# Earlier, per-pair reload of the post-convolution tokens into t0, and the matching wait of the attention residual

A Trainium2 kernel in raw Bass, reviewed for correctness before it was run.

## The reference

~~~python
import numpy as np
import jax
import jax.numpy as jnp
def _softmax(x, axis=-1):
    return jax.nn.softmax(x, axis=axis)
def _gelu(x):
    return jax.nn.gelu(x, approximate=True)
def _silu(x):
    return jax.nn.silu(x)
def _sigmoid(x):
    return jax.nn.sigmoid(x)
def _layernorm(x, axis=-1, eps=1e-05):
    m = jnp.mean(x, axis=axis, keepdims=True)
    v = jnp.var(x, axis=axis, keepdims=True)
    return (x - m) / jnp.sqrt(v + eps)
def _scatter_add(tgt, idx, src, axis=0):
    return tgt.at[idx].add(src)
def _segment_sum(src, seg, n):
    return jax.ops.segment_sum(src, seg, n)
kernel_name = 'mk_conv_attn_hybrid_d2_conv_nchw128_r4_a0959e'
def setup_inputs(seed: int=0):
    np.random.seed(seed)
    _w = jnp.asarray
    def _rec_inputs():
        import jax
        import jax.numpy as jnp
        _gk = jax.random.key(seed)
        x = -0.0002422 + 1 * jax.random.normal(jax.random.fold_in(_gk, 1), (32, 32, 16, 25), jnp.float32)
        return x
    x = _rec_inputs()
    def _L0_conv_setup():
        import jax, jax.numpy as jnp
        import numpy as np
        B, CIN, COUT, T, V = (32, 32, 32, 16, 25)
        CB = COUT // 4
        K = 5
        EPS = 1e-05
        def _bn(x, p):
            g, b, m, v = (p[0], p[1], p[2], p[3])
            s = g / jnp.sqrt(v + EPS)
            return x * s[None, :, None, None] + (b - m * s)[None, :, None, None]
        def _c1x1(x, W):
            return jnp.einsum('oc,bctv->botv', W, x)
        def _tconv(x, W, d):
            return jax.lax.conv_general_dilated(x, W[:, :, :, None], window_strides=(1, 1), padding=((2 * d, 2 * d), (0, 0)), rhs_dilation=(d, 1), dimension_numbers=('NCHW', 'OIHW', 'NCHW'))
        key = jax.random.key(seed)
        ks = iter(jax.random.split(key, 40))
        def adj(k):
            r = jax.random.uniform(k, (V, V))
            a = jnp.minimum(((r < 0.12) | (r.T < 0.12)).astype(jnp.float32) + jnp.eye(V, dtype=jnp.float32), 1.0)
            return a / jnp.maximum(a.sum(axis=1, keepdims=True), 1e-06)
        def bnp(k, c):
            k1, k2, k3, k4 = jax.random.split(k, 4)
            return jnp.stack([1.0 + 0.1 * jax.random.normal(k1, (c,)), 0.1 * jax.random.normal(k2, (c,)), 0.1 * jax.random.normal(k3, (c,)), jax.random.uniform(k4, (c,), minval=0.5, maxval=1.5)])
        def w(k, shape, fan_in):
            return jax.random.normal(k, shape) * (1.0 / np.sqrt(fan_in))
        inp = {'x': jax.random.normal(next(ks), (B, CIN, T, V), dtype=jnp.float32), 'A_learned': jax.random.normal(next(ks), (V, V), dtype=jnp.float32), 'A_flat': adj(next(ks)), 'A_intra': adj(next(ks)), 'A_inter': adj(next(ks)), 'Wgc': w(next(ks), (COUT, CIN), CIN), 'bn_gc': bnp(next(ks), COUT), 'Wb1': w(next(ks), (CB, COUT), COUT), 'bn_b1': bnp(next(ks), CB), 'Wt1': w(next(ks), (CB, CB, K), CB * K), 'bn_t1': bnp(next(ks), CB), 'Wb2': w(next(ks), (CB, COUT), COUT), 'bn_b2': bnp(next(ks), CB), 'Wt2': w(next(ks), (CB, CB, K), CB * K), 'bn_t2': bnp(next(ks), CB), 'Wb3': w(next(ks), (CB, COUT), COUT), 'bn_b3': bnp(next(ks), CB), 'bn_p3': bnp(next(ks), CB), 'Wb4': w(next(ks), (CB, COUT), COUT), 'bn_b4': bnp(next(ks), CB)}
        return inp
    _L0_conv_all = _L0_conv_setup()
    _L0_conv_in = {k: v for k, v in _L0_conv_all.items() if k in ('A_learned', 'A_flat', 'A_intra', 'A_inter', 'Wgc', 'bn_gc', 'Wb1', 'bn_b1', 'Wt1', 'bn_t1', 'Wb2', 'bn_b2', 'Wt2', 'bn_t2', 'Wb3', 'bn_b3', 'bn_p3', 'Wb4', 'bn_b4')}
    del _L0_conv_all
    def _L1_attn_setup():
        import jax, jax.numpy as jnp
        import numpy as np
        EMBED_DIM = 32
        GAMMA = 1.0
        B, S = (4, 1024)
        key = jax.random.key(seed)
        ks = jax.random.split(key, 6)
        return {'inputs': jax.random.normal(ks[0], (B, S, EMBED_DIM), dtype=jnp.float32), 'rotation_params': jax.random.normal(ks[1], (EMBED_DIM * EMBED_DIM,), dtype=jnp.float32), 'entangle_params': jax.random.normal(ks[2], (EMBED_DIM * EMBED_DIM,), dtype=jnp.float32), 'Wq': jax.random.normal(ks[3], (EMBED_DIM, EMBED_DIM), dtype=jnp.float32) / np.sqrt(EMBED_DIM), 'Wk': jax.random.normal(ks[4], (EMBED_DIM, EMBED_DIM), dtype=jnp.float32) / np.sqrt(EMBED_DIM), 'Wv': jax.random.normal(ks[5], (EMBED_DIM, EMBED_DIM), dtype=jnp.float32) / np.sqrt(EMBED_DIM)}
    _L1_attn_all = _L1_attn_setup()
    _L1_attn_in = {k: v for k, v in _L1_attn_all.items() if k in ('rotation_params', 'entangle_params', 'Wq', 'Wk', 'Wv')}
    del _L1_attn_all
    def _L1_ffn_setup():
        import jax, jax.numpy as jnp
        import numpy as np
        BN_EPS = 1e-05
        key = jax.random.key(seed)
        k1, k2, k3 = jax.random.split(key, 3)
        B, T, I, H = (16, 512, 32, 32)
        x = jax.random.normal(k1, (B, T, I), dtype=jnp.float32)
        W = jax.random.normal(k2, (H, I), dtype=jnp.float32) * (1.0 / np.sqrt(I))
        V = jnp.linalg.qr(jax.random.normal(k3, (H, H), dtype=jnp.float32))[0]
        gamma = jnp.ones((H,), dtype=jnp.float32)
        beta = jnp.zeros((H,), dtype=jnp.float32)
        return {'x': x, 'W': W, 'V': V, 'gamma': gamma, 'beta': beta}
    _L1_ffn_all = _L1_ffn_setup()
    _L1_ffn_in = {k: v for k, v in _L1_ffn_all.items() if k in ('W', 'V', 'gamma', 'beta')}
    del _L1_ffn_all
    return {'x': x, 'L0_conv_A_learned': _L0_conv_in['A_learned'], 'L0_conv_A_flat': _L0_conv_in['A_flat'], 'L0_conv_A_intra': _L0_conv_in['A_intra'], 'L0_conv_A_inter': _L0_conv_in['A_inter'], 'L0_conv_Wgc': _L0_conv_in['Wgc'], 'L0_conv_bn_gc': _L0_conv_in['bn_gc'], 'L0_conv_Wb1': _L0_conv_in['Wb1'], 'L0_conv_bn_b1': _L0_conv_in['bn_b1'], 'L0_conv_Wt1': _L0_conv_in['Wt1'], 'L0_conv_bn_t1': _L0_conv_in['bn_t1'], 'L0_conv_Wb2': _L0_conv_in['Wb2'], 'L0_conv_bn_b2': _L0_conv_in['bn_b2'], 'L0_conv_Wt2': _L0_conv_in['Wt2'], 'L0_conv_bn_t2': _L0_conv_in['bn_t2'], 'L0_conv_Wb3': _L0_conv_in['Wb3'], 'L0_conv_bn_b3': _L0_conv_in['bn_b3'], 'L0_conv_bn_p3': _L0_conv_in['bn_p3'], 'L0_conv_Wb4': _L0_conv_in['Wb4'], 'L0_conv_bn_b4': _L0_conv_in['bn_b4'], 'L1_attn_rotation_params': _L1_attn_in['rotation_params'], 'L1_attn_entangle_params': _L1_attn_in['entangle_params'], 'L1_attn_Wq': _L1_attn_in['Wq'], 'L1_attn_Wk': _L1_attn_in['Wk'], 'L1_attn_Wv': _L1_attn_in['Wv'], 'L1_ffn_W': _L1_ffn_in['W'], 'L1_ffn_V': _L1_ffn_in['V'], 'L1_ffn_gamma': _L1_ffn_in['gamma'], 'L1_ffn_beta': _L1_ffn_in['beta']}
def reference(x, L0_conv_A_learned, L0_conv_A_flat, L0_conv_A_intra, L0_conv_A_inter, L0_conv_Wgc, L0_conv_bn_gc, L0_conv_Wb1, L0_conv_bn_b1, L0_conv_Wt1, L0_conv_bn_t1, L0_conv_Wb2, L0_conv_bn_b2, L0_conv_Wt2, L0_conv_bn_t2, L0_conv_Wb3, L0_conv_bn_b3, L0_conv_bn_p3, L0_conv_Wb4, L0_conv_bn_b4, L1_attn_rotation_params, L1_attn_entangle_params, L1_attn_Wq, L1_attn_Wk, L1_attn_Wv, L1_ffn_W, L1_ffn_V, L1_ffn_gamma, L1_ffn_beta):
    import jax
    import jax.numpy as jnp
    def _L0_conv_ref(x, A_learned, A_flat, A_intra, A_inter, Wgc, bn_gc, Wb1, bn_b1, Wt1, bn_t1, Wb2, bn_b2, Wt2, bn_t2, Wb3, bn_b3, bn_p3, Wb4, bn_b4):
        import jax, jax.numpy as jnp
        import numpy as np
        B, CIN, COUT, T, V = (32, 32, 32, 16, 25)
        CB = COUT // 4
        K = 5
        EPS = 1e-05
        def _bn(x, p):
            g, b, m, v = (p[0], p[1], p[2], p[3])
            s = g / jnp.sqrt(v + EPS)
            return x * s[None, :, None, None] + (b - m * s)[None, :, None, None]
        def _c1x1(x, W):
            return jnp.einsum('oc,bctv->botv', W, x)
        def _tconv(x, W, d):
            return jax.lax.conv_general_dilated(x, W[:, :, :, None], window_strides=(1, 1), padding=((2 * d, 2 * d), (0, 0)), rhs_dilation=(d, 1), dimension_numbers=('NCHW', 'OIHW', 'NCHW'))
        res = x
        h = CIN // 2
        x = jnp.concatenate([x[:, :h], jnp.einsum('bctv,vw->bctw', x[:, h:], A_flat)], axis=1)
        x = jnp.concatenate([jnp.einsum('bctv,vw->bctw', x[:, :h], A_intra), jnp.einsum('bctv,vw->bctw', x[:, h:], A_inter)], axis=1)
        Al = jnp.abs(A_learned)
        d = jnp.maximum(Al.sum(axis=1), 1e-06) ** (-0.5)
        An = d[:, None] * Al * d[None, :]
        x_agg = jnp.einsum('bctv,vw->bctw', x, An)
        y = jax.nn.relu(_bn(_c1x1(x + x_agg, Wgc), bn_gc))
        b1 = _bn(_tconv(jax.nn.relu(_bn(_c1x1(y, Wb1), bn_b1)), Wt1, 1), bn_t1)
        b2 = _bn(_tconv(jax.nn.relu(_bn(_c1x1(y, Wb2), bn_b2)), Wt2, 2), bn_t2)
        p = jax.nn.relu(_bn(_c1x1(y, Wb3), bn_b3))
        p = jax.lax.reduce_window(p, -jnp.inf, jax.lax.max, (1, 1, 3, 1), (1, 1, 1, 1), ((0, 0), (0, 0), (1, 1), (0, 0)))
        b3 = _bn(p, bn_p3)
        b4 = _bn(_c1x1(y, Wb4), bn_b4)
        out = jnp.concatenate([b1, b2, b3, b4], axis=1)
        return jax.nn.relu(out + res)
    def _L1_attn_ref(inputs, rotation_params, entangle_params, Wq, Wk, Wv):
        import jax, jax.numpy as jnp
        import numpy as np
        EMBED_DIM = 32
        GAMMA = 1.0
        B, S = (4, 1024)
        D = EMBED_DIM
        rot = rotation_params.reshape(D, -1)
        ent = entangle_params.reshape(D, -1)
        rotated = jnp.einsum('bsd,de->bse', inputs, rot)
        entangled = jnp.einsum('bsd,de->bse', inputs, ent)
        Q = jnp.einsum('bsd,ed->bse', rotated, Wq)
        K = jnp.einsum('bsd,ed->bse', entangled, Wk)
        V = jnp.einsum('bsd,ed->bse', inputs, Wv)
        q2 = jnp.sum(Q * Q, axis=-1)
        k2 = jnp.sum(K * K, axis=-1)
        qk = jnp.einsum('bqd,bkd->bqk', Q, K)
        dist2 = q2[:, :, None] + k2[:, None, :] - 2.0 * qk
        scores = jnp.exp(-GAMMA * dist2)
        attn = jax.nn.softmax(scores, axis=-1)
        return jnp.einsum('bqk,bkd->bqd', attn, V)
    def _L1_ffn_ref(x, W, V, gamma, beta):
        import jax, jax.numpy as jnp
        import numpy as np
        BN_EPS = 1e-05
        B, T, H = (x.shape[0], x.shape[1], W.shape[0])
        Wx = jnp.einsum('bti,hi->bth', x, W)
        flat = Wx.reshape(B * T, H)
        mean = jnp.mean(flat, axis=0)
        var = jnp.var(flat, axis=0)
        Wx = ((flat - mean) * jax.lax.rsqrt(var + BN_EPS) * gamma + beta).reshape(B, T, H)
        Vt = V.T
        def step(yt, wx_t):
            yt = jax.nn.sigmoid(wx_t + yt @ Vt)
            return (yt, yt)
        y0 = jnp.zeros((B, H), dtype=Wx.dtype)
        _, ys = jax.lax.scan(step, y0, jnp.swapaxes(Wx, 0, 1))
        return jnp.swapaxes(ys, 0, 1)
    def _gn(v, G=32, eps=1e-05):
        B_, C_, H_, W_ = v.shape
        g = v.reshape(B_, G, C_ // G, H_, W_)
        m = jnp.mean(g, axis=(2, 3, 4), keepdims=True)
        s = jnp.var(g, axis=(2, 3, 4), keepdims=True)
        return ((g - m) / jnp.sqrt(s + eps)).reshape(v.shape)
    def _ln_c(v, eps=1e-06):
        m = jnp.mean(v, axis=1, keepdims=True)
        s = jnp.var(v, axis=1, keepdims=True)
        return (v - m) / jnp.sqrt(s + eps)
    def _ln_t(v, eps=1e-05):
        m = jnp.mean(v, axis=-1, keepdims=True)
        s = jnp.var(v, axis=-1, keepdims=True)
        return (v - m) / jnp.sqrt(s + eps)
    def _to_tokens(v):
        B_, C_, H_, W_ = v.shape
        return v.reshape(B_, C_, H_ * W_).transpose(0, 2, 1)
    def _from_tokens(t, like):
        B_, C_, H_, W_ = like.shape
        return t.transpose(0, 2, 1).reshape(B_, C_, H_, W_)
    x = _L0_conv_ref(x, L0_conv_A_learned, L0_conv_A_flat, L0_conv_A_intra, L0_conv_A_inter, L0_conv_Wgc, L0_conv_bn_gc, L0_conv_Wb1, L0_conv_bn_b1, L0_conv_Wt1, L0_conv_bn_t1, L0_conv_Wb2, L0_conv_bn_b2, L0_conv_Wt2, L0_conv_bn_t2, L0_conv_Wb3, L0_conv_bn_b3, L0_conv_bn_p3, L0_conv_Wb4, L0_conv_bn_b4)
    t = _to_tokens(x)
    t = t + _L1_attn_ref(_ln_t(t), L1_attn_rotation_params, L1_attn_entangle_params, L1_attn_Wq, L1_attn_Wk, L1_attn_Wv)
    t = t + _L1_ffn_ref(_ln_t(t), L1_ffn_W, L1_ffn_V, L1_ffn_gamma, L1_ffn_beta)
    x = _from_tokens(t, x)
    return x
_drawn_inputs = setup_inputs
def setup_inputs(seed=0):
    import zlib
    import numpy as np
    out = dict(_drawn_inputs(seed))
    spreads = {'L1_ffn_gamma': (1.0, 0.587), 'L1_ffn_beta': (0.0, 0.549)}
    factors = {}
    for name, (base, spread) in spreads.items():
        noise = np.random.default_rng([zlib.crc32(name.encode()), seed]).standard_normal(out[name].shape)
        drawn = base * np.exp(spread * noise) if base else spread * noise
        out[name] = jnp.asarray(drawn.astype(out[name].dtype))
    for name, factor in factors.items():
        out[name] = (out[name] * factor).astype(out[name].dtype)
    return out
~~~

## The kernel before

This version passed the check below.

Parts that the change does not touch are left out, as marked.

~~~python
from contextlib import ExitStack
import numpy as np
import concourse.bass as bass
from concourse import mybir
F32 = mybir.dt.float32
BF16 = mybir.dt.bfloat16
I32 = mybir.dt.int32
ALU = mybir.AluOpType
ACT = mybir.ActivationFunctionType
B, C, T, V = 32, 32, 16, 25
N = T * V
NB = 4
G = B // NB
PAIRS = G // 2
P = NB * C
BR, CB, K = 4, C // 4, 5
CH = C // 2
TT, MT = 4, 100
OUTER = (-2, -1, 1, 2)
PAD = 4 * V
EPS = 1e-5
L = 10
NC = N // L
UNROLL = 5
BANKS = (0, 1, 2, 3, 1)
COLS = G * NC
HALF = COLS // 2
FULL = N // P
TAIL = N - FULL * P
TILES = NB * FULL + 1
UNITS = (TILES + 1) // 2
ADDS = NB * (FULL - 1)
PROB = TILES * N
RB = 8
TWO_ONES = float(np.frombuffer(np.uint32(0x3F803F80).tobytes(), np.float32)[0])
ARENA = 12600
MEET = (2.0 ** -18) ** 2
COLUMNS = {}
# ... lines 39 to 43 left out
LATE_W = _place(0, ("center", P), ("mean", P), ("wT", P), ("w", P), ("vT", P), ("avg4", P), ("tail_ones", P),
                ("mix", P), ("branch", P), ("taps", 2 * C), ("center_b", P), ("middle", P), ("rotT", P), ("wqT", P), ("entT", P),
                ("wkT", P), ("wvT", P), ("sel", C))
ALL_W = _place(LATE_W, ("al", MT), ("alT", MT), ("intraT", MT), ("interT", MT), ("flatT", MT), ("ident", P),
               ("bn_g", 3), ("bn_b", 3), ("bn_m", 3), ("bn_v", 3), ("keep", 3), ("pass", 3), ("not_first", 1),
               ("third", 1), ("gamma", 1), ("beta", 1), ("eps", 1), ("ones", C))
def build(nc, x_tok, x, consts, out):
    with ExitStack() as ctx:
        def sb(name, shape, dt=F32):
            return ctx.enter_context(nc.sbuf_tensor(name, shape, dt))
        def sem(name):
            return ctx.enter_context(nc.semaphore(name))
# ... lines 56 to 74 left out
        ps = ctx.enter_context(nc.psum_tensor("ps", [P, 8, 512], F32))
# ... lines 76 to 80 left out
        def piece(width, dt=F32):
            a = arena[:, cut[0]:cut[0] + width]
            cut[0] += width
            return a if dt == F32 else a.bitcast(dt)
        xks = piece(2 * TT * P).rearrange("p (g n) -> p g n", g=2)
        xk = [xks[:, h, :] for h in range(2)]
# ... lines 87 to 108 left out
        dka, dqa, dkb, dqb = (nc.dram_tensor(name, [G, P, n * N], BF16, kind="Internal").ap()
                              for name, n in (("dka", 4), ("dqa", 4), ("dkb", 2), ("dqb", 2)))
        dt = nc.dram_tensor("dt", [PAIRS, P, 2 * N], F32, kind="Internal").ap()
        de = nc.dram_tensor("de", [PAIRS, P, N], BF16, kind="Internal").ap()
        def col(n, w=1, rows=P):
            return small[0:rows, n:n + w]
        rowsum, dmax, dln, dcol = (col(n, 1, MT) for n in range(4))
        bn_ln, bn_r, bn_s, bn_ms, bn_h = (col(4 + 3 * n, 3) for n in range(5))
        bn_s2, bn_h2 = col(19, 3), col(22, 3)
        mv, mm, tot, m2, vv, lnv, rsv, scl, msc, shf, okc = (
            col(25, 2), col(27, 2), col(29, 2), *(col(n) for n in range(31, 39)))
        S_GC, S_Z, S_POST = 0, 1, 2
        K_AT, Q_AT = (0, 1, 2), (1, 2, 0)
        t_stored, t_in = (sem(n) for n in ("t_stored", "t_in"))
        early_in, late_in, x_tok_in, x_in, one_rows, e_stored, out_done = (
            sem(n) for n in ("early_in", "late_in", "x_tok_in", "x_in", "one_rows",
                             "e_stored", "out_done"))
        kq_stored = [sem("kq_stored0"), sem("kq_stored1")]
        operands_in = [sem("operands_in0"), sem("operands_in1")]
        zeroed, abs_done, dve_c, act_c, pe_c, mlo_ready, prep_done = (
            sem(n) for n in ("zeroed", "abs_done", "dve_c", "act_c", "pe_c", "mlo_ready", "prep_done"))
        (v_mixed, y0_ready, mixed, y_ready, branched, zp_ready, mx_ready, u_ready, u_act, pooled, tapped, ts_ready,
         t0_ready) = (
            sem(n) for n in ("v_mixed", "y0_ready", "mixed", "y_ready", "branched", "zp_ready", "mx_ready",
                             "u_ready", "u_act", "pooled", "tapped", "ts_ready", "t0_ready"))
        (centered, sq_ready, var_done, ln_ready, rstd_ready, xl_ready, kq_done, k1_ready, q1_ready, rk_ready,
         rq_ready, seconds, parts_ready, v_done, v_ready, e_done, es_ready, e_step, e_ready) = (
            sem(n) for n in ("centered", "sq_ready", "var_done", "ln_ready", "rstd_ready", "xl_ready", "kq_done",
                             "k1_ready", "q1_ready", "rk_ready", "rq_ready", "seconds", "parts_ready", "v_done",
                             "v_ready", "e_done", "es_ready", "e_step", "e_ready"))
        (s_done, e1_done, p_ready, part_sum, psum_used, sums_done, vb_ready, pv_done, rden_ready, nrm_ready,
         t1_ready) = (
            sem(n) for n in ("s_done", "e1_done", "p_ready", "part_sum", "psum_used", "sums_done", "vb_ready",
                             "pv_done", "rden_ready", "nrm_ready", "t1_ready"))
        centered2, sq2_ready, var2_done, ln2_ready, rs2_ready, xl2_ready, wx_done, stat_ready = (
            sem(n) for n in ("centered2", "sq2_ready", "var2_done", "ln2_ready", "rs2_ready", "xl2_ready",
                             "wx_done", "stat_ready"))
        bn_c, bn_pe, bn_act, wsc_ready, start_ok, cmp_c, cmp_pe, flag_ok, added = (
            sem(n) for n in ("bn_c", "bn_pe", "bn_act", "wsc_ready", "start_ok", "cmp_c", "cmp_pe", "flag_ok",
                             "added"))
        pre = [sem("pre0"), sem("pre1")]
        y_ok = [sem("y_ok0"), sem("y_ok1")]
        CREDIT = 2
        CREDIT1 = 1
        CREDIT_DMA = 16
        OUT_G = 2
        def by_step(t, s):
            return t[:, :, :].rearrange("p g (c s) -> p s (g c)", s=L)[:, bass.ds(s, 1), :].rearrange("p o n -> p (o n)")
        NORM_BANKS = (6, 7)
        LAST_BANKS = {G - 3: NORM_BANKS, G - 2: (6, 1), G - 1: (2, 3)}
        def apart(eng):
            eng.wait_ge(early_in, 16)
        def tiles(u):
            return 2 * u, min(2 * u + 2, TILES)
        def slot(par, u):
            return (par * UNITS + u) % 2
        ACT_TAPS = (2, 3)
        pre_t = outs
        def tap_input(par, j, k):
            o = PAD + V * OUTER[k] * (j + 1)
            return tap_in[par][j][C * k:C * k + C, :], zp[par][C * j:C * j + C, o:o + N]
        def at(t, g):
            return t[:, bass.ds(g, 1), :].rearrange("p o n -> p (o n)")
        block = ctx.enter_context(nc.Block())
        @block.sync
        def _(sp):
            sp.dma_start(cst[:, LATE_W:], consts[:, LATE_W:]).then_inc(early_in, 16)
            def load_tokens(i):
                sp.dma_start(xks[0:MT], x_tok[2 * i:2 * i + 2].rearrange("g p n -> p g n")).then_inc(x_tok_in, 16)
            def store(i):
                for par in range(2):
                    g = 2 * i + par
                    sp.wait_ge(parts_ready, 2 * g + 2)
                    kpp, qpp = kp[par], qp[par]
                    for scratch, lo, hi, part in (
                            (dka, 0, 2, kpp[:, 0:1].to_broadcast([P, 2, N])),
                            (dka, 2, 4, kpp[:, 1:2].to_broadcast([P, 2, N])),
                            (dqa, 0, 2, qpp[:, 1:3]), (dqa, 2, 4, qpp[:, 1:3]),
                            (dkb, 0, 2, kpp[:, 0:3:2]),
                            (dqb, 0, 2, qpp[:, 0:2])):
                        sp.dma_start(scratch[bass.ds(g, 1), :, N * lo:N * hi].rearrange("o p (s n) -> (o p) s n", n=N),
                                     part).then_inc(kq_stored[par], 16)
                sp.wait_ge(e_ready, i + 1 + CREDIT1)
                sp.dma_start(de[bass.ds(i, 1)].rearrange("o p n -> p (o n)"), ep[:, 2, :]).then_inc(e_stored, 16)
            def load_operands(i, par):
                g = 2 * i + par
                sp.wait_ge(kq_stored[par], 96 * i + 96 + CREDIT_DMA)
                sp.wait_ge(e_stored, 16 * i + 16 + CREDIT_DMA)
                for dst, scratch, n in ((ka, dka, 4), (qa, dqa, 4), (kb, dkb, 2), (qb, dqb, 2)):
                    sp.dma_start(dst[par][0:n * C, :, :], scratch[bass.ds(g, 1)].rearrange(
                        "o (b c) (s n) -> (c s) (o b) n", b=NB, n=N)).then_inc(operands_in[par], 16)
                rows = de[bass.ds(i, 1)].rearrange("o (g h b r) n -> g h r (o b) n", g=2, h=2, b=NB)
                for h, (dst, row) in enumerate(((kb, 2 * C), (qb, 2 * C + 3))):
                    sp.dma_start(dst[par][row:row + 3, :, :], rows[par, h, 0:3]).then_inc(operands_in[par], 16)
            def store_t(i):
                sp.wait_ge(t0_ready, 2 * i + 2)
                sp.dma_start(dt[bass.ds(i, 1)].rearrange("o p n -> (o p) n"),
                             pre_t[:, bass.ds(2 * i, 2), :].rearrange("p g n -> p (g n)")).then_inc(t_stored, 16)
            def load_t(i):
                sp.wait_ge(t_stored, 16 * i + 16)
                for b in range(NB):
                    sp.dma_start(t0[C * b:C * b + C, 2 * i:2 * i + 2, :].rearrange("p g n -> p (g n)"),
                                 dt[i].rearrange("(j b r) n -> b j r n", j=BR, b=NB)[b]).then_inc(t_in, 16)
            load_tokens(0)
            sp.dma_start(cst[:, 0:LATE_W], consts[:, 0:LATE_W]).then_inc(late_in, 16)
            sp.dma_start(t0[:, :, :], x.rearrange("g p n -> p g n")).then_inc(x_in, 16)
            for s in (*kq_stored, e_stored):
                sp.sem_inc(s, CREDIT_DMA)
            sp.wait_ge(zeroed, 8)
            for h in range(2):
                sp.dma_start(kb[h][67:70, :, :], qb[h][64:67, :, :]).then_inc(one_rows, 16)
            sp.wait_ge(one_rows, 32)
            for i in range(PAIRS - 1):
                sp.wait_ge(v_mixed, 2 * i + 2)
                load_tokens(i + 1)
            store_t(0)
            store(0)
            for par in range(2):
                load_operands(0, par)
            with sp.Fori(1, PAIRS) as i:
                store_t(i)
                store(i)
            for i in range(PAIRS):
                load_t(i)
            with sp.Fori(1, PAIRS) as i:
                for par in range(2):
                    sp.wait_ge(s_done, UNITS * (2 * i + par - 1))
                    load_operands(i, par)
            def store_output(sums):
                sp.wait_ge(added, L * sums)
                for g in range(0, G, OUT_G):
                    sp.dma_start(out[g:g + OUT_G].rearrange("g p n -> p g n"),
                                 outs[:, g:g + OUT_G, :]).then_inc(out_done, 16)
                sp.wait_ge(out_done, 16 * (G // OUT_G) * sums)
            store_output(1)
            sp.wait_ge(flag_ok, 1)
            with sp.If(sp.value_load(flag[0:1, 0:1], min_val=0, max_val=1) != 0):
                store_output(2)
        @block.gpsimd
        def _(pool):
            fills = [(zp[h][:, o:o + PAD], 0.0) for h in range(2) for o in (0, PAD + N)]
            fills += [(t[h][64:96, :, :].rearrange("p b n -> p (b n)").bitcast(F32), v)
                      for t, v in ((kb, 0.0), (qb, TWO_ONES)) for h in range(2)]
            for n, (t, v) in enumerate(fills):
                if n:
                    pool.wait_ge(zeroed, n)
                nc.gpsimd.memset(t, v).then_inc(zeroed, 1)
            pool.wait_ge(zeroed, len(fills))
            pool.wait_ge(early_in, 16)
            def square_parts(i):
                a, b, f = (ep[:, s, :] for s in range(3))
                pool.wait_ge(es_ready, 2 * i + 2 + CREDIT)
                pool.wait_ge(e_stored, 16 * i + CREDIT_DMA)
                nc.gpsimd.tensor_tensor(a, es, c_("not_first").to_broadcast([P, N]), ALU.mult).then_inc(e_step, 1)
                pool.wait_ge(e_step, 3 * i + 1)
                nc.gpsimd.tensor_tensor(es, es, a, ALU.add).then_inc(e_step, 1)
                pool.wait_ge(e_step, 3 * i + 2)
                nc.gpsimd.tensor_tensor(b, es, c_("third").to_broadcast([P, N]), ALU.mult).then_inc(e_step, 1)
                pool.wait_ge(e_step, 3 * i + 3)
                nc.gpsimd.tensor_tensor(f, es, b, ALU.add).then_inc(e_ready, 1)
            def values(g, par):
                nc.gpsimd.tensor_copy(vb[:, par, 0:P * FULL],
                                      vst[:, bass.ds(g, 1), 0:P * FULL].rearrange("p o n -> p (o n)"))
                nc.gpsimd.tensor_tensor(
                    vb[:, par, P * FULL:].rearrange("p (b c) -> p b c", b=NB),
                    vst[:, bass.ds(g, 1), P * FULL:].to_broadcast([P, NB, C]),
                    c_("tail_ones").rearrange("p (b c) -> p b c", b=NB), ALU.mult).then_inc(vb_ready, 1)
            square_parts(0)
            for par in range(2):
                values(par, par)
            with pool.Fori(1, PAIRS) as i:
                square_parts(i)
            with pool.Fori(0, PAIRS - 1) as i:
                for par in range(2):
                    pool.wait_ge(pv_done, 2 * i + par + 1)
                    apart(pool)
                    values(2 * i + 2 + par, par)
        @block.scalar
        def _(act):
            nc.scalar.preload_act_table_set("natural_log_exp_and_others")
            act.wait_ge(early_in, 16)
            nc.scalar.activation(dd, c_("al", MT), ACT.Abs, accum_out=rowsum)
            nc.scalar.activation(t2, c_("alT", MT), ACT.Abs).then_inc(abs_done, 1)
            nc.scalar.activation(bn_ln, c_("bn_v"), ACT.Ln, bias=c_("eps")).then_inc(act_c, 1)
            act.wait_ge(act_c, 1)
            nc.scalar.activation(bn_r, bn_ln, ACT.Exp, scale=-0.5).then_inc(act_c, 1)
            act.wait_ge(dve_c, 1)
            nc.scalar.activation(dln, dmax, ACT.Ln).then_inc(act_c, 1)
            act.wait_ge(act_c, 3)
            nc.scalar.activation(dcol, dln, ACT.Exp, scale=-0.5).then_inc(act_c, 1)
            act.wait_ge(prep_done, 1)
            def y_relu(i):
                for par in range(2):
                    act.wait_ge(mixed, 2 * i + par + 1)
                    nc.scalar.activation(y4[par], ps[:, 2 * par + 1, 0:N], ACT.Relu, bias=bn_h2[:, S_GC:S_GC + 1],
                                         scale=bn_s2[:, S_GC:S_GC + 1]).then_inc(y_ready, 1)
            def branches(i):
                for par in range(2):
                    act.wait_ge(branched, 2 * i + par + 1)
                    for lo, hi, f in ((0, 96, ACT.Relu), (96, P, ACT.Identity)):
                        last = nc.scalar.activation(zp[par][lo:hi, PAD:PAD + N], ps[lo:hi, 2 * par, 0:N], f,
                                                    bias=bn_h2[lo:hi, S_Z:S_Z + 1], scale=bn_s2[lo:hi, S_Z:S_Z + 1])
                    last.then_inc(zp_ready, 1)
                for par in range(2):
                    act.wait_ge(zp_ready, 2 * i + par + 1)
                    for k in ACT_TAPS:
                        last = nc.scalar.copy(*tap_input(par, 1, k))
                    last.then_inc(u_act, 1)
            def t_relu(i):
                for par in range(2):
                    g = 2 * i + par
                    act.wait_ge(ts_ready, g + 1)
                    nc.scalar.activation(at(pre_t, g), ts[par], ACT.Relu,
                                         bias=bn_h2[:, S_POST:S_POST + 1]).then_inc(t0_ready, 1)
            def squares(i):
                for par in range(2):
                    act.wait_ge(centered, 2 * i + par + 1)
                    nc.scalar.activation(sq[par], ps[:, 4 + 2 * par, 0:N], ACT.Square).then_inc(sq_ready, 1)
            def inverse_roots(i):
                for par in range(2):
                    act.wait_ge(var_done, 2 * i + par + 1)
                    nc.scalar.activation(rstd[par], ps[:, 5 + 2 * par, 0:N], ACT.Ln,
                                         bias=c_("eps")).then_inc(ln_ready, 1)
                for par in range(2):
# ... lines 333 to 353 left out
            t_relu(0)
            with act.Fori(0, PAIRS - 1) as i:
                squares(i)
                y_relu(i + 1)
# ... lines 358 to 373 left out
            def norm2(g, step, banks=NORM_BANKS):
# ... lines 375 to 377 left out
                elif step == 1:
# ... lines 379 to 381 left out
                    nc.scalar.activation(rs2, ps[:, banks[1], 0:N], ACT.Ln, bias=c_("eps")).then_inc(ln2_ready, 1)
                else:
                    act.wait_ge(ln2_ready, g + 1)
                    nc.scalar.activation(rs2, rs2, ACT.Exp, scale=-0.5).then_inc(rs2_ready, 1)
            def weights(g, par):
                since = g if isinstance(g, int) else G
                if since > 1:
                    act.wait_ge(pv_done, g - 1)
                for u in range(UNITS):
                    if since == 1 and u == 2:
                        for h in range(2):
                            act.wait_ge(kq_stored[h], 96 * PAIRS + CREDIT_DMA)
                    inner(g, par, u)
                    if u:
# ... lines 396 to 402 left out
            for step, first, end in ((squares, 0, 2), (inverse_roots, 2, 3), (kq_firsts, 3, 5),
                                     (v_and_squares, 5, UNITS)):
                step(PAIRS - 1)
                for u in range(first, end):
                    inner(0, 0, u)
                    if u:
                        outer(0, 0, u - 1)
            for g in range(1, 4):
                weights(g, g % 2)
            with act.Fori(2, PAIRS) as i:
                for par in range(2):
                    weights(2 * i + par, par)
# ... lines 415 to 427 left out
            def steps(base, count):
                with act.Fori(0, count // UNROLL) as i:
                    for k, bank in enumerate(BANKS):
                        s = UNROLL * i + k
# ... lines 432 to 439 left out
            act.wait_ge(flag_ok, 1)
            with act.If(act.value_load(flag[0:1, 0:1], min_val=0, max_val=1) != 0):
                with act.Fori(0, NC - 1) as k:
                    steps(2 * L + L * k, L)
        @block.vector
        def _(dve):
# ... lines 446 to 472 left out
            dve.wait_ge(zeroed, 4)
            def y_copy(i):
                for par in range(2):
                    dve.wait_ge(v_mixed, 2 * i + par + 1)
                    nc.vector.tensor_copy(y0[par], ps[:, 2 * par, 0:N]).then_inc(y0_ready, 1)
            def tap_inputs(i):
                for par in range(2):
                    g = 2 * i + par
                    z = zp[par]
                    dve.wait_ge(zp_ready, g + 1)
                    nc.vector.tensor_tensor(mx[par][64:96, :], z[64:96, PAD - V:PAD - V + N],
                                            z[64:96, PAD + V:PAD + V + N], ALU.max).then_inc(mx_ready, 1)
                    for j in range(2):
                        for k in range(len(OUTER)):
                            if j == 0 or k not in ACT_TAPS:
                                last = nc.vector.tensor_copy(*tap_input(par, j, k))
                        last.then_inc(u_ready, 1)
                        if j == 0:
                            dve.wait_ge(mx_ready, g + 1)
                            mid = z[64:96, PAD:PAD + N]
                            nc.vector.tensor_tensor(mid, mid, mx[par][64:96, :], ALU.max).then_inc(pooled, 1)
            def add_x(i):
                for par in range(2):
                    dve.wait_ge(tapped, 2 * i + par + 1)
                    nc.vector.scalar_tensor_tensor(out=ts[par], in0=ps[:, 2 * par + 1, 0:N],
                                                   scalar=bn_s2[:, S_POST:S_POST + 1], in1=at(t0, 2 * i + par),
                                                   op0=ALU.mult, op1=ALU.add).then_inc(ts_ready, 1)
            def norm(i):
                for par in range(2):
                    g = 2 * i + par
                    dve.wait_ge(rstd_ready, g + 1)
                    nc.vector.tensor_tensor(xl[par], ps[:, 4 + 2 * par, 0:N], rstd[par],
                                            ALU.mult).then_inc(xl_ready, 1)
            def rests(i):
                for par in range(2):
                    g = 2 * i + par
                    dve.wait_ge(k1_ready, g + 1)
                    nc.vector.tensor_tensor(rk[par], ps[:, 4 + 2 * par, 0:N], kp[par][:, K_AT[0], :],
                                            ALU.subtract).then_inc(rk_ready, 1)
                    dve.wait_ge(q1_ready, g + 1)
                    nc.vector.tensor_tensor(rq[par], ps[:, 5 + 2 * par, 0:N], qp[par][:, Q_AT[0], :],
                                            ALU.subtract).then_inc(rq_ready, 1)
            def parts(i):
                for par in range(2):
                    g = 2 * i + par
                    for n, (r, p, slots) in enumerate(((rk, kp, K_AT), (rq, qp, Q_AT))):
                        dve.wait_ge((rk_ready, rq_ready)[n], g + 1)
                        nc.vector.tensor_copy(p[par][:, slots[1], :], r[par]).then_inc(seconds, 1)
                    for n, (r, p, slots) in enumerate(((rk, kp, K_AT), (rq, qp, Q_AT))):
                        dve.wait_ge(seconds, 2 * g + n + 1)
                        nc.vector.tensor_tensor(p[par][:, slots[2], :], r[par], p[par][:, slots[1], :],
                                                ALU.subtract).then_inc(parts_ready, 1)
            dve.wait_ge(x_in, 16)
            y_copy(0)
            tap_inputs(0)
            add_x(0)
            with dve.Fori(0, PAIRS - 1) as i:
                y_copy(i + 1)
                norm(i)
                tap_inputs(i + 1)
                rests(i)
                add_x(i + 1)
                parts(i)
            norm(PAIRS - 1)
            rests(PAIRS - 1)
            parts(PAIRS - 1)
            def add_tiles(g, par, u):
                dve.wait_ge(p_ready, UNITS * g + u + 1)
                for t in range(*tiles(u)):
                    b, k = divmod(t, FULL)
                    if b == NB or k == 0:
                        continue
                    dst = psum[:, par, b, :]
                    if k == 1:
                        a = prob[par][:, t - 1, :]
                    else:
                        a = dst
                        dve.wait_ge(part_sum, ADDS * g + (FULL - 1) * b + k - 1)
                    nc.vector.tensor_tensor(dst, a, prob[par][:, t, :], ALU.add).then_inc(part_sum, 1)
            def reciprocals(g, first=False):
                dve.wait_ge(sums_done, g + 1)
                if first:
                    for h in range(2):
                        dve.wait_ge(kq_stored[h], 96 * PAIRS + CREDIT_DMA)
                else:
                    dve.wait_ge(nrm_ready, g)
                nc.vector.reciprocal(rden, ps[:, 5, 0:N]).then_inc(rden_ready, 1)
            def quotient(g, first=False):
                dve.wait_ge(pv_done, g + 1)
                dve.wait_ge(rden_ready, g + 1)
                if not first:
                    dve.wait_ge(t1_ready, g)
                nc.vector.tensor_tensor(nrm, ps[:, 4, 0:N], rden, ALU.mult).then_inc(nrm_ready, 1)
            def residual(g):
                dve.wait_ge(nrm_ready, g + 1)
                dve.wait_ge(t_in, 16 * NB * PAIRS)
                nc.vector.tensor_tensor(at(t0, g), at(t0, g), nrm, ALU.add).then_inc(t1_ready, 1)
            def norm2(g, banks=NORM_BANKS):
                dve.wait_ge(rs2_ready, g + 1)
                nc.vector.tensor_tensor(at(xl2, g).rearrange("p (s c) -> p s c", s=L),
                                        ps[:, banks[0], 0:N].rearrange("p (c s) -> p s c", s=L),
                                        rs2.rearrange("p (c s) -> p s c", s=L), ALU.mult).then_inc(xl2_ready, 1)
            def stats(g, banks=NORM_BANKS):
                dve.wait_ge(wx_done, g + 1)
                nc.vector.bn_stats(at(stat, g), ps[:, banks[1], 0:N]).then_inc(stat_ready, 1)
            def attend(g, par):
                since = g if isinstance(g, int) else G
                if since > 1:
                    dve.wait_ge(psum_used, g - 1)
                for u in range(UNITS - 1):
                    add_tiles(g, par, u)
                    if since > 2 and u == 0:
                        norm2(g - 3)
                    if since > 0 and u == 2:
                        reciprocals(g - 1, first=since == 1)
                    if since > 2 and u == 2:
                        stats(g - 3)
                    if since > 0 and u == 4:
                        quotient(g - 1, first=since == 1)
                        residual(g - 1)
            for g in range(4):
                attend(g, g % 2)
            with dve.Fori(2, PAIRS) as i:
                for par in range(2):
                    attend(2 * i + par, par)
            norm2(G - 3)
            stats(G - 3)
            reciprocals(G - 1)
            norm2(G - 2, LAST_BANKS[G - 2])
            quotient(G - 1)
            residual(G - 1)
            stats(G - 2, LAST_BANKS[G - 2])
            norm2(G - 1, LAST_BANKS[G - 1])
            stats(G - 1, LAST_BANKS[G - 1])
            bc = [0]
            def blink(ins):
                link(ins, bn_c, bc)
            dve.wait_ge(stat_ready, G + CREDIT1)
            blink(nc.vector.bn_aggr(mv, stat[:, :, :].rearrange("p g s -> p (g s)")))
            blink(nc.vector.tensor_tensor(m2, mv[:, 0:1], mv[:, 0:1], ALU.mult))
            nc.vector.tensor_copy(mm[:, 0:1], mv[:, 0:1])
            blink(nc.vector.tensor_tensor(mm[:, 1:2], mv[:, 1:2], m2, ALU.add))
            dve.wait_ge(bn_pe, 1)
            nc.vector.tensor_copy(tot, ps[:, 5, 0:2]).then_inc(cmp_c, 1)
            dve.wait_ge(cmp_c, 1)
            nc.vector.tensor_tensor(m2, tot[:, 0:1], tot[:, 0:1], ALU.mult).then_inc(cmp_c, 1)
            dve.wait_ge(cmp_c, 2)
            blink(nc.vector.tensor_tensor(vv, tot[:, 1:2], m2, ALU.subtract))
            dve.wait_ge(bn_act, 2)
            blink(nc.vector.tensor_tensor(scl, rsv, c_("gamma"), ALU.mult))
            blink(nc.vector.tensor_scalar(diag[:, :], c_("ident"), scl, None, ALU.mult))
            blink(nc.vector.tensor_tensor(msc, tot[:, 0:1], scl, ALU.mult))
            blink(nc.vector.tensor_tensor(shf, c_("beta"), msc, ALU.subtract))
            nc.vector.memset(yb[:, 0, :, :], 0.0).then_inc(start_ok, 1)
            dve.wait_ge(bn_pe, 2)
            nc.vector.tensor_copy(wsc[:, :], ps[:, 6, 0:P]).then_inc(wsc_ready, 1)
            def chain(base):
                for h in range(2):
                    dve.wait_ge(y_ok[h], base + CREDIT)
                nc.vector.tensor_copy(yb[:, 0, :, 1:NC], yb[:, L, :, 0:NC - 1]).then_inc(start_ok, 1)
            chain(L)
            nc.vector.tensor_copy(ys, yb[:, L, :, :]).then_inc(cmp_c, 1)
            def add_residual():
                with dve.Fori(0, L // UNROLL) as i:
                    for k in range(UNROLL):
                        j = UNROLL * i + k
                        for h in range(2):
                            dve.wait_ge(y_ok[h], L + j + 1 + CREDIT)
                        nc.vector.tensor_tensor(by_step(outs, j), by_step(t0, j),
                                                yb[:, bass.ds(j + 1, 1), :, :].rearrange("p o g c -> p (o g c)"),
                                                ALU.add).then_inc(added, 1)
            add_residual()
            dve.wait_ge(cmp_c, 3)
            nc.vector.tensor_tensor(yd, yb[:, L, :, :], ys, ALU.subtract).then_inc(cmp_c, 1)
            dve.wait_ge(cmp_c, 4)
            nc.vector.tensor_tensor(ys, yd, yd, ALU.mult).then_inc(cmp_c, 1)
            dve.wait_ge(cmp_c, 5)
            nc.vector.tensor_scalar(yd, ys, MEET, None, ALU.is_le, ALU.add, accum_out=okc).then_inc(cmp_c, 1)
            dve.wait_ge(cmp_pe, 1)
            nc.vector.tensor_scalar(flag[0:1, 0:1], ps[0:1, 7, 0:1], float(P * COLS), None,
                                    ALU.not_equal).then_inc(flag_ok, 1)
            dve.wait_ge(flag_ok, 1)
            with dve.If(dve.value_load(flag[0:1, 0:1], min_val=0, max_val=1) != 0):
                with dve.Fori(0, NC - 1) as k:
                    chain(2 * L + L * k)
                for h in range(2):
                    dve.wait_ge(y_ok[h], 2 * L + L * (NC - 1) + CREDIT)
                dve.wait_ge(out_done, 16 * (G // OUT_G))
                add_residual()
        @block.tensor
        def _(pe):
# ... lines 664 to 679 left out
            def mix_v(i):
                pe.wait_ge(x_tok_in, 16 * i + 16)
                for par in range(2):
                    if not isinstance(i, int):
                        pe.wait_ge(zp_ready, 2 * i + par - 1)
                    for tt in range(TT):
# ... lines 686 to 691 left out
            def mix_c(i):
                for par in range(2):
                    pe.wait_ge(y0_ready, 2 * i + par + 1)
                    if not isinstance(i, int):
                        pe.wait_ge(ts_ready, 2 * i + par - 1)
                    mm_(ps[:, 2 * par + 1, 0:N], c_("mix"), y0[par], start=True, stop=True).then_inc(mixed, 1)
# ... lines 698 to 751 left out
            taps(0)
            with pe.Fori(0, PAIRS - 1) as i:
                mix_v(i + 1)
                center(i)
# ... lines 756 to 761 left out
            def scores(g, par, u):
                if u >= 2 or not isinstance(g, int) or g > 0:
                    pe.wait_ge(e1_done, UNITS * g + u - 1)
                for t in range(*tiles(u)):
                    bank = 2 * slot(par, u) + t % 2
                    if t < TILES - 1:
                        blocks = [(0, t // FULL, P * (t % FULL), P)]
                    else:
                        blocks = [(C * b, b, N - C, C) for b in range(NB)]
                    for row, b, o, keys in blocks:
# ... lines 772 to 814 left out
            PRODUCTS_AT = (1, 2, 4, 5)
            def attend(g, par):
                since = g if isinstance(g, int) else G
                for u in range(UNITS):
                    scores(g, par, u)
# ... lines 820 to 831 left out
            for step, first, end in ((center, 0, 2), (variance, 2, 3), (project_kq, 3, 5), (project_v, 5, UNITS)):
                step(PAIRS - 1)
                for u in range(first, end):
                    scores(0, 0, u)
            pe.wait_ge(v_ready, G + CREDIT)
            pe.wait_ge(es_ready, G + CREDIT)
            for g in range(1, 4):
                pe.wait_ge(operands_in[g % 2], 96 * (g // 2 + 1))
                attend(g, g % 2)
            with pe.Fori(2, PAIRS) as i:
                for par in range(2):
                    g = 2 * i + par
# ... lines 844 to 862 left out
            def steps(base, sweep, count):
                with pe.Fori(0, count // UNROLL) as i:
                    for k, bank in enumerate(BANKS):
                        s = UNROLL * i + k
# ... lines 867 to 882 left out
            pe.wait_ge(flag_ok, 1)
            with pe.If(pe.value_load(flag[0:1, 0:1], min_val=0, max_val=1) != 0):
                with pe.Fori(0, NC - 1) as k:
                    steps(2 * L + L * k, k + 2, L)
def _blocks(a, n):
# ... lines 888 to 892 left out
def _constants(i):
# ... lines 894 to 905 left out
    bn[:, :, 0] = np.tile(i["L0_conv_bn_gc"], (1, NB))
    for j, name in enumerate(("bn_b1", "bn_b2", "bn_b3", "bn_b4")):
        bn[:, C * j:C * j + C, 1] = np.tile(i["L0_conv_" + name], (1, NB))
# ... lines 909 to 920 left out
    put("gamma", np.tile(i["L1_ffn_gamma"], NB)[:, None])
    put("beta", np.tile(i["L1_ffn_beta"], NB)[:, None])
# ... lines 923 to 959 left out
    put("avg4", np.tile(np.eye(C, dtype=f) / NB, (NB, NB)))
    return m
def kernel(**inputs):
    import concourse.bacc as bacc
    from concourse.bass_utils import run_bass_kernel_spmd
    i = {k: np.asarray(v) for k, v in inputs.items()}
# ... lines 966 to 970 left out
    args = [nc.dram_tensor(k, a.shape, F32, kind="ExternalInput").ap() for k, a in arrays.items()]
    out = nc.dram_tensor("out", (G, P, N), F32, kind="ExternalOutput").ap()
# ... lines 973 to 976 left out
~~~

## The change

The post-convolution activations go out to the DRAM scratch `dt` and come back in token order into `t0`. Instead of issuing all four reloads after the last store, the sync engine now reloads pair i-1 while it waits for pair i, and puts the last reload behind the operand loads. Each reload waits for the previous one, so the count in `t_in` tells which pairs have landed. The first residual additions then wait only for their own pair rather than for all four.

~~~diff
--- before.py
+++ after.py
@@ -205,8 +205,10 @@
                 sp.dma_start(dt[bass.ds(i, 1)].rearrange("o p n -> (o p) n"),
                              pre_t[:, bass.ds(2 * i, 2), :].rearrange("p g n -> p (g n)")).then_inc(t_stored, 16)
             def load_t(i):
                 sp.wait_ge(t_stored, 16 * i + 16)
+                if i:
+                    sp.wait_ge(t_in, 16 * NB * i)
                 for b in range(NB):
                     sp.dma_start(t0[C * b:C * b + C, 2 * i:2 * i + 2, :].rearrange("p g n -> p (g n)"),
                                  dt[i].rearrange("(j b r) n -> b j r n", j=BR, b=NB)[b]).then_inc(t_in, 16)
             load_tokens(0)
@@ -224,17 +226,17 @@
             store_t(0)
             store(0)
             for par in range(2):
                 load_operands(0, par)
-            with sp.Fori(1, PAIRS) as i:
+            for i in range(1, PAIRS):
+                load_t(i - 1)
                 store_t(i)
                 store(i)
-            for i in range(PAIRS):
-                load_t(i)
             with sp.Fori(1, PAIRS) as i:
                 for par in range(2):
                     sp.wait_ge(s_done, UNITS * (2 * i + par - 1))
                     load_operands(i, par)
+            load_t(PAIRS - 1)
             def store_output(sums):
                 sp.wait_ge(added, L * sums)
                 for g in range(0, G, OUT_G):
                     sp.dma_start(out[g:g + OUT_G].rearrange("g p n -> p g n"),
@@ -564,9 +566,9 @@
                     dve.wait_ge(t1_ready, g)
                 nc.vector.tensor_tensor(nrm, ps[:, 4, 0:N], rden, ALU.mult).then_inc(nrm_ready, 1)
             def residual(g):
                 dve.wait_ge(nrm_ready, g + 1)
-                dve.wait_ge(t_in, 16 * NB * PAIRS)
+                dve.wait_ge(t_in, 16 * NB * (g // 2 + 1 if isinstance(g, int) else PAIRS))
                 nc.vector.tensor_tensor(at(t0, g), at(t0, g), nrm, ALU.add).then_inc(t1_ready, 1)
             def norm2(g, banks=NORM_BANKS):
                 dve.wait_ge(rs2_ready, g + 1)
                 nc.vector.tensor_tensor(at(xl2, g).rearrange("p (s c) -> p s c", s=L),
~~~

## The check

The check is the build for the chip, then a run in the instruction-level simulator with its race detector on. The run must end, and the outputs must be finite and agree with the reference within bounds. The ways it can end:

A. it passes
B. a data race: two accesses to the same memory (SBUF, PSUM or DRAM) that nothing orders, a PSUM bank conflict among them
C. a semaphore race: a wait that different increments can meet, or an increment or clear that is not ordered with a wait and can change what the wait sees
D. deadlock or hang: instructions wait on each other for ever, whether the build finds the cycle, the simulator stops, or the run times out
E. NaN or inf turns up in an output or on the way
F. wrong values: finite, but they differ from the reference by more than the check allows
G. a read of memory that was never written or still holds another tile's data, or an access out of bounds
H. the build refuses the kernel: no space, an operand or instruction that the hardware rules do not allow, or a check of the builder such as low-precision accumulation
I. the chip stops the program with an error

## The review, before the run

Numbers: G = 8, PAIRS = 4, NB = 4, FULL = 3, TILES = 13, UNITS = 7, ADDS = 8.

**Checked and found safe**
- `t0` reuse: `load_t(i)` overwrites the x that `add_x(i)` reads. `add_x` raises `ts_ready`, `t_relu` raises `t0_ready`, `store_t(i)` waits `2 * i + 2`, and `load_t(i)` waits `t_stored >= 16 * i + 16`. Write-after-read is ordered, and other pairs use other columns.
- `dt`: only stores 0..i have been issued when `load_t(i)` waits, for i = 0 to 2 inside the loop and for i = 3 after it. No later store can fill the count.
- `t_in`: each reload adds 4 × 16 = 64, and `sp.wait_ge(t_in, 16 * NB * i)` holds reload i until the earlier ones have landed. A value of 64·k therefore means exactly pairs 0..k-1.
- Integer residuals: g = 0, 1, 2 wait for 64, 64, 128, and residual(7) waits for 256. Each covers its own pair.
- Unrolling `Fori(1, PAIRS)` into Python: `bass.ds(i, 1)` and the waits already took an integer in `store(0)`.
- `outs` doubles as `pre_t`. The output additions still come long after `t_in` reached 256, hence after every `store_t` was read.
- Numerics, shapes and layouts are unchanged.

**Least trusted: where `load_t(PAIRS - 1)` now stands**

It follows the loop with `sp.wait_ge(s_done, UNITS * (2 * i + par - 1))`. SP issues in order. The last trip (i = 3, par = 1) waits for s_done >= 42, meaning every score unit of g = 0 to 5. Until then `t_in` cannot exceed 192.

On the vector engine, `attend(2 * i + par, par)` runs in a `Fori` from g = 4. Its g is not an int, so `residual(g - 1)` takes the `else PAIRS` branch and waits for 256. The first such call is residual(3), in attend(4) at u == 4. It needs only pair 1, yet it waits for pair 3.

Can the tensor engine finish scores(5) while DVE stands there?
- DVE has done add_tiles for u = 0..4 of g = 4: tiles 1, 2, 4, 5, 7, 8. So `part_sum` = 32 + 6 = 38, and tiles 10 and 11 wait behind the residual.
- The row sums of g = 4 need all 40. `reciprocals(g - 1)` at u == 2 of the next attend consumes `sums_done >= g`, so PE should produce them at the end of attend(4) or early in attend(5), between score units.
- `t1_ready` stays at 3. The second-norm pipeline trails by two to three groups: DVE does `norm2(g - 3)` at u == 0 and `stats(g - 3)` at u == 2. PE's centering of g = 3 would therefore fall in attend(5) and need residual(3).
- `xl2_ready` for g = 2 comes from DVE's attend(5) at u == 0, which is never reached. PE's FFN product for that group waits on it.

The body of PE's attend is not shown. To escape, it would have to place all of these after scores(5, par, 6), which does not fit DVE's consumption points or `PRODUCTS_AT = (1, 2, 4, 5)`.

The cycle is: SP waits for s_done 42; PE in attend(5) waits for DVE's sums or residual; DVE waits for t_in 256; the last 64 of those belong to the DMAs behind SP's wait.

Before the change every `load_t` preceded the operand loop, so the same conservative 256 was harmless. Earlier waits do not block: PE's attend(4) needs only part_sum 32, t1_ready 3 and norm2(1), all supplied. The stall should come at g = 4/5. No data or semaphore race appears before it.

Chances: A 5%, B 2%, C 2%, D 88%, E 0.5%, F 1%, G 0.5%, H 0.5%, I 0.5%.

Forecast: D

## The result

The version deadlocked.

~~~text
DeadlockException: Deadlock detected!
simulate(): machine quiescent with 8 timeline(s) still parked — deadlock:
  core 0 I-222: parked on SemWait { wait: SyncWait { sync_type: semaphore, id: 152, ant_name: Some("s_done"), wait_mode: sem_ge_reg, wait_value: None, wait_reg: Some("SP_tmp_218") }, receive_overhead_ns: 0 }
  core 0 I-2604: parked on SemWait { wait: SyncWait { sync_type: semaphore, id: 155, ant_name: Some("part_sum"), wait_mode: sem_ge_reg, wait_value: None, wait_reg: Some("PE_tmp_2601") }, receive_overhead_ns: 12 }
  core 0 I-3418: parked on SemWait { wait: SyncWait { sync_type: semaphore, id: 101, ant_name: Some("t_in"), wait_mode: sem_ge_imm, wait_value: Some(256), wait_reg: None }, receive_overhead_ns: 11 }
  core 0 I-354: parked on SemWait { wait: SyncWait { sync_type: semaphore, id: 159, ant_name: Some("pv_done"), wait_mode: sem_ge_reg, wait_value: None, wait_reg: Some("Pool_tmp_351") }, receive_overhead_ns: 8 }
  core 0 I-786: parked on SemWait { wait: SyncWait { sync_type: semaphore, id: 152, ant_name: Some("s_done"), wait_mode: sem_ge_reg, wait_value: None, wait_reg: Some("Activation_tmp_783") }, receive_overhead_ns: 8 }
  core 0 I-788: parked on DeviceAcquire { device: Engine { engine: Activation, component: WAIT_STAGE }, role: OTHER, parts: DeviceParts { mask: 65535, mode: 0 } }
  core 0 I-790: parked on DeviceAcquire { device: Engine { engine: Activation, component: WAIT_STAGE }, role: OTHER, parts: DeviceParts { mask: 65535, mode: 0 } }
  core 0 I-792: parked on DeviceAcquire { device: Engine { engine: Activation, component: WAIT_STAGE }, role: OTHER, parts: DeviceParts { mask: 65535, mode: 0 } }
  Core 0: PE waits for DVE, DVE waits for SP, SP waits for PE.
  The program has branches, so an instruction said to be still to come may never run.
  Core 0: PE is stuck at I-2604 (EventSemaphore, just before kernel.py:784): part_sum (Sem155) is 38 and must be >= 40. DVE I-1498 (TensorTensor, kernel.py:553) adds 1 on each pass of its loop, and DVE is stuck in that loop at I-3418; 15 more instructions would add to it.
  Core 0: DVE is stuck at I-3418 (FusedRegOps, just before kernel.py:571): t_in (Sem101) is 192 and must be >= 256. SP I-251 (DMACopy, kernel.py:212) would add 16, but comes 14 instructions after I-222, where SP is stuck; 3 more instructions would add to it.
  Core 0: SP is stuck at I-222 (EventSemaphore, just before kernel.py:198): s_done (Sem152) is 39 and must be >= 42. PE I-2448 (Matmult, kernel.py:775) adds 1 on each pass of its loop, and PE is stuck in that loop at I-2604; 13 more instructions would add to it.
[cut]
~~~

## The repair

A later version passed the same check. Against the failing version:

~~~diff
--- before.py
+++ after.py
@@ -225,23 +225,24 @@
                 load_tokens(i + 1)
             store_t(0)
             store(0)
             for par in range(2):
                 load_operands(0, par)
             for i in range(1, PAIRS):
                 load_t(i - 1)
                 store_t(i)
                 store(i)
-            with sp.Fori(1, PAIRS) as i:
+            for i in range(1, PAIRS):
                 for par in range(2):
                     sp.wait_ge(s_done, UNITS * (2 * i + par - 1))
                     load_operands(i, par)
-            load_t(PAIRS - 1)
+                if i == 1:
+                    load_t(PAIRS - 1)
             def store_output(sums):
                 sp.wait_ge(added, L * sums)
                 for g in range(0, G, OUT_G):
                     sp.dma_start(out[g:g + OUT_G].rearrange("g p n -> p g n"),
                                  outs[:, g:g + OUT_G, :]).then_inc(out_done, 16)
                 sp.wait_ge(out_done, 16 * (G // OUT_G) * sums)
             store_output(1)
             sp.wait_ge(flag_ok, 1)
             with sp.If(sp.value_load(flag[0:1, 0:1], min_val=0, max_val=1) != 0):
~~~

## Which parts matter

Each of these was run through the same check:

- only the part of the repair at lines 234 to 234 (from `with sp.Fori(1, PAIRS) as i:`) of the failing version: deadlocked, as before
- only the part of the repair at lines 238 to 238 (from `load_t(PAIRS - 1)`) of the failing version: was refused by the build ("ValueError: Cannot take boolean of RuntimeValue at compile time! Try & or | instead /   line 976, in kernel: build(nc, *args, out) /   line 173, in build: @block.sync")

## Why

**The lines.** Two places close the cycle together. On the sync engine (SP), `load_t(PAIRS - 1)` now stands after the loop whose trips do `sp.wait_ge(s_done, UNITS * (2 * i + par - 1))`. On the vector engine (DVE), `residual(g)` waits for `16 * NB * (g // 2 + 1 if isinstance(g, int) else PAIRS)`. Inside `dve.Fori(2, PAIRS)` g is not an int, so the value is 16 · 4 · 4 = 256, all four reloads, whichever pair the residual touches.

**Code order and counts**

- SP: the last wait of the loop (i = 3, par = 1) asks for s_done >= 7 · 6 = 42. It comes before the fourth reload. Three reloads have been issued and have landed, so `t_in` is 3 · 64 = 192.
- DVE: the first residual with a runtime g is `residual(g - 1)` in attend(4), at u == 4, which is residual(3). It comes before `add_tiles` of u = 5. By then g = 0 to 3 gave 4 · 8 = 32 sums, and u = 0 to 4 of g = 4 gave tiles 1, 2, 4, 5, 7 and 8. So `part_sum` is 38; tiles 10 and 11 are still to come.
- PE: s_done is 39 = 5 · 7 + 4, so four score units of g = 5 are counted. PE's next step waits for part_sum >= 40 = 5 · 8, all sums of g = 4. That wait comes before the remaining score units that would bring s_done to 42.

Now the cycle reads off. PE waits for DVE's last two sums, which stand behind the `t_in` wait. DVE waits for the fourth reload, which stands behind the `s_done` wait. SP waits for three more score units, which stand behind the `part_sum` wait. The tool prints exactly 38 of 40, 192 of 256 and 39 of 42. The parked Activation and Pool instructions are not in its cycle.

Before the change all four `load_t` calls preceded the operand loop. The 256 then stood behind no `s_done` wait of SP, and the same wait on DVE was harmless.

**The repair.** Issuing `load_t(PAIRS - 1)` at `if i == 1`, after both operand loads of that trip, cures the fault. The reload now stands behind s_done >= 14, the score units of g = 0 and 1, and the residuals met up to then wait for a pair whose reload SP has already issued. The 256 can therefore arrive before residual(3) asks for it. No wait is dropped, so this removes the dependency and does not silence the check.

The parts decide what each line does. Turning `sp.Fori(1, PAIRS)` into a Python `range` alone still deadlocked, since the reload stayed last. Moving the reload alone was refused, because `i == 1` cannot be tested on a runtime value at build. The move is the cure, and the unrolling is what lets it be written there.

Two other forms are not run. One places `load_t(PAIRS - 1)` before the operand loop and keeps the `Fori`. The other makes the runtime residual wait only for its own pair.

**Not settled.** The line of PE's `part_sum` wait is among those left out, so its exact place in attend(5) comes from the counts and the tool's text. No run shows what the early reloads gain in time.

## On a chip

The same three waits would hang a chip, because the cycle is in the program order of three engines and needs no particular timing. The Trainium skill's page "Debugging Trainium Hangs" lists an unsatisfiable set of semaphore waits as a cause of kernel hangs, which end in an execution timeout; no run on a chip is shown.

## The review in hindsight

The forecast was right, and so was the cycle it named. The deciding step was to ask what `load_t(PAIRS - 1)` now stands behind. That gave s_done >= 42 on SP against the `else PAIRS` branch of `residual`, with `part_sum` = 38 and `t_in` at 192, the figures the tool printed.

One point was left open and one was overstated. For the tensor engine's side the review offered three candidates: the sums, `t1_ready` and `xl2_ready`. It did not settle which came first; the run shows the sums. It also stated as fact that "PE's attend(4) needs only part_sum 32, t1_ready 3 and norm2(1), all supplied", though those waits are in lines left out and the list is not complete: `stat_ready`, raised by stats(1), is among the others. Nothing hung on that: the `part_sum` stall came where the review expected it, at g = 4/5.

## What to carry to other kernels

When a DMA is moved later in an in-order engine's stream, list every wait it now stands behind and follow each to the engine that raises it. Then look for a consumer of the moved DMA on that path.
A wait that asks for more than its own data is free of deadlock only while no part of the count depends on work that stands behind that wait. Check both branches of such a wait, the Python-integer one and the runtime one.
Turning a runtime loop into a Python loop did not by itself break the cycle here; the place of the issuing line did.
